# A change to a kernel

A Trainium2 kernel in raw Bass. Each change is traced through the code before it is run; then its result is given, and at the end why.

## The inputs

From the reference program:

~~~python
kernel_name = 'mk_adaln_d1_jaxref_r8_7e6d00'
_drawn_inputs = setup_inputs
def setup_inputs(seed: int=0):
    np.random.seed(seed)
    _w = jnp.asarray
    def _L0_attn_setup():
        import jax, jax.numpy as jnp
        import numpy as np
        B, S, D = (8, 256, 128)
        EPS = 1e-07
        def _loc_weights(steps):
            idx = jnp.arange(steps)
            location = jnp.abs(idx[None, :] - idx[:, None]).astype(jnp.float32)
            lw = 1.0 / (location + EPS) * (location != 0).astype(jnp.float32)
            return lw
        key = jax.random.key(seed)
        kx, kw = jax.random.split(key)
        x = jax.random.normal(kx, (B, S, D), dtype=jnp.float32)
        limit = float(np.sqrt(6.0 / (D + D)))
        W = jax.random.uniform(kw, (D, D), dtype=jnp.float32, minval=-limit, maxval=limit)
        b = jnp.zeros((D,), dtype=jnp.float32)
        return {'x': x, 'W': W, 'b': b}
    _L0_attn_in = _L0_attn_setup()
    def _L0_ffn_setup():
        import jax, jax.numpy as jnp
        import numpy as np
        D_MODEL, D_FF, N_EXPERTS, TOP_K = (128, 512, 8, 2)
        BATCH, SEQ = (2, 256)
        key = jax.random.key(seed)
        ks = jax.random.split(key, 10)
        s = 0.02
        return {'x': jax.random.normal(ks[0], (BATCH, SEQ, D_MODEL), jnp.float32), 'Wg': jax.random.normal(ks[1], (D_MODEL, N_EXPERTS), jnp.float32) * s, 'W1': jax.random.normal(ks[2], (N_EXPERTS, D_MODEL, D_FF), jnp.float32) * s, 'b1': jnp.zeros((N_EXPERTS, D_FF), jnp.float32), 'W2': jax.random.normal(ks[3], (N_EXPERTS, D_FF, D_MODEL), jnp.float32) * s, 'b2': jnp.zeros((N_EXPERTS, D_MODEL), jnp.float32), 'Ws1': jax.random.normal(ks[4], (D_MODEL, D_FF), jnp.float32) * s, 'bs1': jnp.zeros((D_FF,), jnp.float32), 'Ws2': jax.random.normal(ks[5], (D_FF, D_MODEL), jnp.float32) * s, 'bs2': jnp.zeros((D_MODEL,), jnp.float32)}
    _L0_ffn_in = _L0_ffn_setup()
    _L0_c = _w((lambda *s: np.random.randn(*s).astype(np.float32) * 0.05)(8, 128))
    _L0_wmod = _w((lambda *s: np.random.randn(*s).astype(np.float32) * 0.05)(128, 6 * 128) * 128 ** (-0.5))
    _d = {'L0_attn_x': _L0_attn_in['x'], 'L0_attn_W': _L0_attn_in['W'], 'L0_attn_b': _L0_attn_in['b'], 'L0_ffn_Wg': _L0_ffn_in['Wg'], 'L0_ffn_W1': _L0_ffn_in['W1'], 'L0_ffn_b1': _L0_ffn_in['b1'], 'L0_ffn_W2': _L0_ffn_in['W2'], 'L0_ffn_b2': _L0_ffn_in['b2'], 'L0_ffn_Ws1': _L0_ffn_in['Ws1'], 'L0_ffn_bs1': _L0_ffn_in['bs1'], 'L0_ffn_Ws2': _L0_ffn_in['Ws2'], 'L0_ffn_bs2': _L0_ffn_in['bs2'], 'L0_c': _L0_c, 'L0_wmod': _L0_wmod}
    _x0 = _d['L0_attn_x']
    _d['L0_attn_x'] = jax.random.normal(jax.random.fold_in(jax.random.key(seed), 1), (8, 1024, 128), dtype=_x0.dtype)
    del _x0
    return _d
def setup_inputs(seed=0):
    import zlib
    import numpy as np
    out = dict(_drawn_inputs(seed))
    spreads = {'L0_attn_b': (0.0, 0.8),
     'L0_ffn_b1': (0.0, 0.8),
     'L0_ffn_b2': (0.0, 0.462),
     'L0_ffn_bs1': (0.0, 0.8),
     'L0_ffn_bs2': (0.0, 0.336)}
    factors = {'L0_attn_W': 8.0,
     'L0_ffn_Wg': 2.872,
     'L0_ffn_W1': 5.207,
     'L0_ffn_W2': 4.073,
     'L0_ffn_Ws1': 3.706,
     'L0_ffn_Ws2': 2.849}
    for name, (base, spread) in spreads.items():
        noise = np.random.default_rng([zlib.crc32(name.encode()), seed]).standard_normal(out[name].shape)
        drawn = base * np.exp(spread * noise) if base else spread * noise
        out[name] = jnp.asarray(drawn.astype(out[name].dtype))
    for name, factor in factors.items():
        out[name] = (out[name] * factor).astype(out[name].dtype)
    return out
~~~

## The kernel

This version passes the check below. Parts that the changes do not touch are left out, as marked.

~~~python
from contextlib import ExitStack
import numpy as np
import concourse.bass as bass
from concourse import mybir
F32 = mybir.dt.float32
F32R = mybir.dt.float32r
I32 = mybir.dt.int32
U32 = mybir.dt.uint32
ALU = mybir.AluOpType
ACT = mybir.ActivationFunctionType
AX = mybir.AxisListType
P = 128
B, S, D = 8, 1024, 128
G = S // P
T = B * S
E, F = 8, 512
# ... lines 17 to 20 left out
SMALL = 256
K = TILE // P
# ... lines 23 to 27 left out
SPARE = E * REGION
# ... lines 29 to 34 left out
EPS_ATT = 1e-7
# ... lines 36 to 41 left out
AHEAD = 2 + (B - 2) // 2
# ... lines 43 to 55 left out
class Chain:
    def __init__(self, eng, sem, start):
        self.eng, self.sem, self.start, self.n = eng, sem, start, 0
    def __call__(self, ins, wait=True):
        ins.then_inc(self.sem, 1)
        self.n += 1
        if wait:
            self.eng.wait_ge(self.sem, self.now())
    def now(self):
        return self.start + self.n
def adaln_moe(nc, x, c_t, wmod, w_att, b_att, wg, packs, out):
    with ExitStack() as ctx:
        def sb(name, shape, dt=F32):
            return ctx.enter_context(nc.sbuf_tensor(name, shape, dt))
        def ps(name, shape):
            return ctx.enter_context(nc.psum_tensor(name, shape, F32))
        def sem(name):
            return ctx.enter_context(nc.semaphore(name))
# ... lines 74 to 80 stand in the diff
        minus_half = sb("minus_half", [P, B * G])
        expert_no = sb("expert_no", [P, G, E])
# ... lines 83 to 94 left out
        mod = sb("mod", [P, B, 5, D])
# ... lines 96 to 102 left out
        shift = sb("shift", [P, B * G])
        stats2 = sb("stats2", [P, G, 6])
# ... lines 105 to 115 stand in the diff
        normal = [a.rearrange("p (g d) -> p g d", g=G) for a in
                  (w_ring[:, PACK:PACK + NORMAL], w_ring[:, PACK + NORMAL:PACK + 2 * NORMAL], rows_all[:, 0:NORMAL])]
        work = sb("work", [P, 4 * S + 2 * G * ROW])
        prob = work[:, 0:4 * S].rearrange("p (t s) -> p t s", t=4)
        att_gate = work[:, 4 * S:5 * S].rearrange("p (b d) -> p b d", b=B)
        silu_b = work[:, 5 * S:6 * S].rearrange("p (b q) -> p b q", b=B)
        h_hi, h_lo, q_hi, q_lo = ([sb(f"{n}{i}", [D, S], F32R) for i in range(2)] for n in ("h_hi", "h_lo", "q_hi", "q_lo"))
        watt_hi = sb("watt_hi", [D, D], F32R)
        watt_lo = sb("watt_lo", [D, D], F32R)
        den = sb("den", [P, G])
        rden = sb("rden", [P, G])
        row_1 = sb("row_1", [P, G, ROW])
        last_1 = work[:, 4 * S:4 * S + G * ROW].rearrange("p (g r) -> p g r", g=G)
        last_2 = work[:, 4 * S + G * ROW:4 * S + 2 * G * ROW].rearrange("p (g r) -> p g r", g=G)
# ... lines 130 to 164 left out
        rows_1, rows_2 = (row_1, last_1), (row_2, last_2)
# ... lines 166 to 175 left out
        score = ps("score", [P, 4, 512])
        value = ps("value", [P, 3, 512])
# ... lines 178 to 185 stand in the diff
        shared_loaded = sem("shared_loaded")
        const_ready = sem("const_ready")
# ... lines 188 to 193 left out
        last_step = sem("last_step")
# ... lines 195 to 203 left out
        ln1_pool_step = sem("ln1_pool_step")
        ln1_rstd = sem("ln1_rstd")
# ... lines 206 to 211 stand in the diff
        h_hi_ready = sem("h_hi_ready")
        h_split = sem("h_split")
# ... lines 214 to 217 left out
        qt_ready = sem("qt_ready")
        score_ready = sem("score_ready")
# ... lines 220 to 226 stand in the diff
        rden_ready = sem("rden_ready")
        ln2_step = sem("ln2_step")
        ln2_moments = sem("ln2_moments")
        ln2_pool_step = sem("ln2_pool_step")
        ln2_rstd = sem("ln2_rstd")
        ln2_xhat = sem("ln2_xhat")
        ln2_mod_step = sem("ln2_mod_step")
        ln2_h = sem("ln2_h")
        second_rows = sem("second_rows")
        last_second = sem("last_second")
        h2t_ps_ready = sem("h2t_ps_ready")
# ... lines 238 to 245 left out
        rank_used = sem("rank_used")
        carried = sem("carried")
        slots_ready = sem("slots_ready")
        scattered = [sem(f"scattered{i}") for i in range(2)]
# ... lines 250 to 285 left out
        def wait(eng, on, count):
            if not isinstance(count, int) or count > 0:
                eng.wait_ge(on, count)
        def exists(b):
            return not isinstance(b, int) or 0 <= b < B
# ... lines 291 to 293 left out
        def wait_alone(eng, *waits):
            for on, v in waits:
                wait(eng, on, v)
                if not isinstance(v, int):
                    eng.sem_inc(places_passed, 1)
        @block.sync
        def _(sp):
# ... lines 301 to 315 left out
            for e in range(E):
                at = sp.value_load(pad_at[0:1, e:e + 1], min_val=0, max_val=SPARE - SMALL)
# ... lines 318 to 323 left out
            for par in range(2):
                sp.wait_ge(scattered[par], 16 * 2 * G * B // 2)
# ... lines 326 to 345 left out
            def store(i):
                b, half = fin_parts[i]
                sp.wait_ge(fin_ready, i + 1)
                at = slice(0, G) if half is None else slice(half * K, half * K + K)
                sp.dma_start(out_v[b, :, at.start * D:at.stop * D],
                             res[:, b * G + at.start:b * G + at.stop, :].rearrange("p g d -> p (g d)")).then_inc(stored, 16)
# ... lines 352 to 360 left out
        def _(pool):
            def rstd_1(b0, b1):
                pool.wait_ge(ln1_moments, b1)
                rs = rstd[:, b0 * G:b1 * G]
                nc.gpsimd.tensor_scalar(rs, moments[:, b0 * G:b1 * G, 1], EPS_LN, None, ALU.add).then_inc(ln1_pool_step, b1 - b0)
                pool.wait_ge(ln1_pool_step, b1)
                nc.gpsimd.tensor_tensor(rs, rs, minus_half[:, 0:(b1 - b0) * G], ALU.pow).then_inc(ln1_rstd, b1 - b0)
            step = Chain(pool, const_step, 0)
            nc.gpsimd.iota(lw_mask[:, :].rearrange("p (g q) -> p g q", q=P), pattern=[[1, 2 * G - 1], [G, P]],
# ... lines 370 to 381 stand in the diff
            step(nc.gpsimd.memset(ones[:, :], 1.0), wait=False)
            for rows in normal:
                step(nc.gpsimd.memset(rows[:, :, D:D + 1], 1.0), wait=False)
            pool.wait_ge(const_step, step.now())
            rstd_1(0, 1)
            step(nc.gpsimd.memset(carry[:, :], 0.0), wait=False)
            step(nc.gpsimd.memset(sums[:, :, :, :], 0.0), wait=False)
            for sums_of in prefix:
                step(nc.gpsimd.memset(sums_of[:, 0:G // 2, :], 0.0), wait=False)
            step(nc.gpsimd.iota(expert_no[:, :, :], pattern=[[0, G], [1, E]], base=0, channel_multiplier=0,
                                allow_small_or_imprecise_dtypes=True), wait=False)
            step(nc.gpsimd.iota(token_no[:, :], pattern=[[1, G]], base=0, channel_multiplier=G,
                                allow_small_or_imprecise_dtypes=True), wait=False)
            step(nc.gpsimd.iota(region_at[:, :], pattern=[[REGION, E]], base=0, channel_multiplier=0,
                                allow_small_or_imprecise_dtypes=True), wait=False)
            step(nc.gpsimd.iota(tile_no[:, :, :], pattern=[[1, LARGE_TILES], [0, E]], base=0, channel_multiplier=0,
                                allow_small_or_imprecise_dtypes=True), wait=False)
            step(nc.gpsimd.iota(pad_rows[:, :, D:D + 1].bitcast(I32), pattern=[[0, SMALL // P]], base=NOWHERE, channel_multiplier=0))
            nc.gpsimd.tensor_copy(carry[0:1, :], region_at[0:1, :]).then_inc(const_ready, 1)
            def modulation(b0, b1, start):
                pool.wait_ge(mod_evac, 2 * b1)
                step = Chain(pool, mod_step, start)
                for at in (0, 2):
                    shift_, scale = (mod[:, b0:b1, at + i, :] for i in range(2))
                    gate = att_gate[:, b0:b1, :] if at == 0 else mod[:, b0:b1, 4, :]
                    sz = half_sign[:, b0:b1, :]
                    step(nc.gpsimd.tensor_scalar(scale, scale, 1.0, None, ALU.add), wait=False)
                    step(nc.gpsimd.tensor_scalar(sz, gate, 0.0, -0.5, ALU.is_ge, ALU.add))
                    step(nc.gpsimd.tensor_tensor(gate, gate, sz, ALU.mult))
                    step(nc.gpsimd.tensor_scalar(gate, gate, 0.125, 4.0, ALU.max, ALU.mult))
                    step(nc.gpsimd.tensor_tensor(gate, gate, sz, ALU.mult))
                    if at == 0:
                        step(nc.gpsimd.tensor_tensor(scale, scale, gate, ALU.mult), wait=False)
                        step(nc.gpsimd.tensor_tensor(shift_, shift_, gate, ALU.mult))
                return start + step.n
            def add_shift(b):
                pool.wait_ge(ln1_xhat, b + 1)
# ... lines 419 to 438 stand in the diff
                                             (rows_1, rows_2)[k][b % 2][:, g, :], None).then_inc(scattered[b % 2], 16)
# ... lines 440 to 486 stand in the diff
                par, n = pos % RING, FRONT + CYCLE * i + pos
                if rows_of(pos) == TILE:
# ... lines 489 to 504 left out
        def _(act):
# ... lines 506 to 511 left out
            nc.scalar.activation(silu[:, :], c_sb[:, :], ACT.Exp, scale=-1.0).then_inc(silu_exp, 1)
            act.wait_ge(distance_ready, 1)
            nc.scalar.activation(lw[:, :], lw_mask[:, :], ACT.Abs).then_inc(distance_abs, 1)
            def modulation(n0, n1):
                for n in range(n0, n1):
                    act.wait_ge(mod_ps_ready, n + 1)
                    if n % 2 == 0:
                        nc.scalar.activation(att_gate[:, n // 2, :], value[:, n % 3, 2 * D:3 * D], ACT.Copy)
                        nc.scalar.activation(mod[:, n // 2, 0:2, :].rearrange("p m d -> p (m d)"),
                                             value[:, n % 3, 0:2 * D], ACT.Copy).then_inc(mod_evac, 1)
                    else:
                        nc.scalar.activation(mod[:, n // 2, 2:5, :].rearrange("p m d -> p (m d)"),
                                             value[:, n % 3, 0:3 * D], ACT.Copy).then_inc(mod_evac, 1)
# ... lines 525 to 531 stand in the diff
                                               scale=rstd[:, at:at + 1], bias=shift[:, at:at + 1])
                if g1 == G:
                    ins.then_inc(ln1_xhat, 1)
            def transposed(b, par, half, bank=misc[:, :]):
                wait_alone(act, (ht_ps_ready, 2 * b + half + 1))
                at = slice(half * 512, half * 512 + 512)
                nc.scalar.activation(h_f[half], bank, ACT.Identity,
                                     scale=mod_col[:, 2, bass.ds(b, 1)], bias=mod_col[:, 0, bass.ds(b, 1)]).then_inc(ht_ready, 1)
                act.wait_ge(ht_ready, 2 * b + half + 1)
                nc.scalar.activation(h_hi[par][:, at], h_f[half], ACT.Copy).then_inc(h_hi_ready, 1)
# ... lines 542 to 545 left out
            def weights(b, t):
                act.wait_ge(score_used, G * b + t + 1)
                nc.scalar.activation(prob[:, t % 4, :], prob[:, t % 4, :], ACT.Tanh).then_inc(tanh_done, 1)
                act.wait_ge(tanh_done, G * b + t + 1)
                nc.scalar.activation(prob[:, t % 4, :], prob[:, t % 4, :], ACT.Exp).then_inc(exp_done, 1)
            def second_copy(b):
                act.wait_ge(ln2_h, b + 1)
                nc.scalar.activation(rows_2[b % 2][:, :, 0:D], rows_1[b % 2][:, :, 0:D], ACT.Copy).then_inc(second_rows, 1)
            def stage_h2t(b, half, bank=misc[:, :]):
                act.wait_ge(h2t_ps_ready, 2 * b + half + 1)
                nc.scalar.activation(h2_t[:, b * S + half * 512:b * S + half * 512 + 512], bank, ACT.Identity,
                                     scale=mod_col[:, 3, b:b + 1], bias=mod_col[:, 1, b:b + 1]).then_inc(h2t_staged, 1)
            def gap_exponent(b):
                act.wait_ge(gap_ready, b + 1)
                nc.scalar.activation(gap_e[:, :], gap[:, :], ACT.Exp).then_inc(gap_exp, 1)
            def batch(b, par):
# ... lines 562 to 568 left out
                if exists(b - 2):
                    gap_exponent(b - 2)
# ... lines 571 to 575 left out
                if exists(b + 1):
                    transposed(b + 1, 1 - par, 1)
                weights(b, 2)
                if exists(b + 1):
# ... lines 580 to 583 left out
                if exists(b + 1):
                    queries(b + 1, 1 - par, 1)
                for part in ahead_2[1:2]:
                    normalise(b + 2, *part)
# ... lines 588 to 601 stand in the diff
                if b == 0:
                    normalise(b + 2)
# ... lines 604 to 614 left out
            def split_x(n, par, src):
                wait(act, up_ready, HALVES * (n - 1))
                rows = src.shape[-1]
                nc.scalar.activation(xt_hi[par][:, 0:rows], src, ACT.Copy).then_inc(x_hi_ready, 1)
# ... lines 619 to 628 left out
            def shared_rows(n):
                return h2_t[:, n * TILE:(n + 1) * TILE]
            act.wait_ge(shared_loaded, 16)
# ... lines 632 to 646 stand in the diff
            split_x(4, 0, shared_rows(4))
            relu(3, w_shared, 1)
            split_x(5, 1, shared_rows(5))
            gap_exponent(B - 1)
            act.wait_ge(h2t_staged, 2 * B)
            for n in range(4, FRONT):
                if 5 < n + 1 < FRONT:
                    split_x(n + 1, (n + 1) % 2, shared_rows(n + 1))
# ... lines 655 to 659 left out
            def expert_x(i, pos):
                act.wait_ge(xt_ps_ready, CYCLE * i + pos + 1)
                split_x(FRONT + CYCLE * i + pos, pos % 2, xt_ps[:, 0:rows_of(pos)])
# ... lines 663 to 695 left out
        def _(dve):
# ... lines 697 to 709 left out
            def shift_1(b0, b1):
                dve.wait_ge(ln1_rstd, b1)
                nc.vector.scalar_tensor_tensor(out=shift[:, b0 * G:b1 * G], in0=moments[:, b0 * G:b1 * G, 0], scalar=-1.0,
                                               in1=rstd[:, b0 * G:b1 * G], op0=ALU.mult, op1=ALU.mult).then_inc(ln1_ready, b1 - b0)
            def moments_2(b):
                moments_of(b, stats2, moments2, ln2_step, ln2_moments, (att_added, b + 1))
# ... lines 716 to 721 left out
            nc.vector.tensor_copy(silu_b[:, :, :], silu[:, :].rearrange("p (b o) -> p b o", o=1).to_broadcast([P, B, P])).then_inc(silu_ready, 1)
# ... lines 723 to 729 left out
            lw_chain(nc.vector.tensor_scalar(lw[:, :], lw[:, :], EPS_ATT, None, ALU.add))
            def location_weights(t):
                at = slice((G - 1 - t) * P, (G - t) * P)
                lw_chain(nc.vector.reciprocal(lw[:, at], lw[:, at]))
                lw_chain(nc.vector.scalar_tensor_tensor(out=lw[:, at], in0=lw_mask[:, at], scalar=0.0, in1=lw[:, at], op0=ALU.not_equal, op1=ALU.mult))
            def split_h(b, par, half):
                at = slice(half * 512, half * 512 + 512)
                dve.wait_ge(h_hi_ready, 2 * b + half + 1)
                nc.vector.tensor_tensor(h_lo[par][:, at], h_f[half], h_hi[par][:, at].bitcast(F32), ALU.subtract).then_inc(h_split, 1)
            def split_q(b, par, half, bank=misc[:, :]):
                at = slice(half * 512, half * 512 + 512)
                dve.wait_ge(q_hi_ready, 2 * b + half + 1)
                nc.vector.scalar_tensor_tensor(out=q_lo[par][:, at], in0=bank, scalar=batt_sb[:, 0:1], in1=q_hi[par][:, at].bitcast(F32),
                                               op0=ALU.add, op1=ALU.subtract).then_inc(qt_ready, 1)
            half_w = lw[:, (G - 1) * P:(G - 1) * P + S // 2], lw[:, (G - 1) * P + S // 2:(G - 1) * P + S]
            lw_chain(nc.vector.reciprocal(half_w[0], half_w[0]))
            dve.wait_ge(watt_hi_ready, 1)
            nc.vector.tensor_tensor(watt_lo[:, :], watt_sb[:, :], watt_hi[:, :].bitcast(F32), ALU.subtract).then_inc(watt_split, 1)
# ... lines 748 to 750 left out
            for half in range(2):
                split_q(0, 0, half, score[:, 2 + half, :])
# ... lines 753 to 764 stand in the diff
                ins.then_inc(ln2_xhat, 1)
            def weigh(b, t):
                if isinstance(b, int) and b == 0 and t > 0:
                    location_weights(t)
                dve.wait_ge(score_ready, G * b + t + 1)
                wait(dve, value_step, G * b + t - 3)
# ... lines 771 to 799 stand in the diff
                nc.vector.tensor_copy(logits[:, :, :].rearrange("p g e -> p (g e)"), misc[:, 0:G * E]).then_inc(logits_ready, 1)
                wait_alone(dve, (logits_ready, b + 1))
# ... lines 802 to 808 left out
                nc.vector.tensor_tensor(gap[:, :], top_v[:, :, 1], top_v[:, :, 0], ALU.subtract).then_inc(gap_ready, 1)
                return step
            def count_chosen(b, step):
                dve.wait_ge(route_step, step.now())
                step(nc.vector.tensor_copy(top_f[:, :, :], top_i[:, :, :]))
                step(nc.vector.tensor_tensor(hot_1[:, :, :], expert_no[:, :, :], top_f[:, :, 0:1].to_broadcast([P, G, E]), ALU.is_equal), wait=False)
                step(nc.vector.tensor_tensor(hot_2[:, :, :], expert_no[:, :, :], top_f[:, :, 1:2].to_broadcast([P, G, E]), ALU.is_equal))
                own = slice(G // 2, G // 2 + G)
                step(nc.vector.tensor_tensor(prefix[0][:, own, :], hot_1[:, :, :], hot_2[:, :, :], ALU.add))
                wait(dve, rank_ps_ready, b)
                for i in range(3):
                    to, by = prefix[1 - i % 2] if i < 2 else prefix[2], slice(G // 2 - 2 ** i, G // 2 + G - 2 ** i)
                    ins = nc.vector.tensor_tensor(to[:, own, :], prefix[i % 2][:, own, :], prefix[i % 2][:, by, :], ALU.add)
# ... lines 822 to 825 left out
            def take_ranks(b):
                dve.wait_ge(rank_ps_ready, b + 1)
                rank = misc[:, 0:E].rearrange("p (o e) -> p o e", o=1).to_broadcast([P, G, E])
                nc.vector.tensor_tensor(place[:, :, :], earlier[:, 0:G, :], rank, ALU.add).then_inc(rank_used, 1)
                nc.vector.tensor_tensor(carry[:, :], carry[:, :], earlier[:, G, :], ALU.add).then_inc(carried, 1)
            def assign(b):
                first_rows, other_rows = rows_1[b % 2], rows_2[b % 2]
                step = Chain(dve, route_step, ROUTE * b + CHOOSE)
                dve.wait_ge(rank_used, b + 1)
                dve.wait_ge(carried, b + 1)
                step(nc.vector.tensor_tensor(hot_1[:, :, :], hot_1[:, :, :], place[:, :, :], ALU.mult), wait=False)
                step(nc.vector.tensor_tensor(hot_2[:, :, :], hot_2[:, :, :], place[:, :, :], ALU.mult))
                step(nc.vector.tensor_reduce(slot_f[:, 0, :], hot_1[:, :, :], AX.X, ALU.add), wait=False)
                step(nc.vector.tensor_reduce(slot_f[:, 1, :], hot_2[:, :, :], AX.X, ALU.add))
                dve.wait_ge(gap_exp, b + 1)
                step(nc.vector.tensor_scalar(gap_1[:, :], gap_e[:, :], 1.0, None, ALU.add))
                step(nc.vector.reciprocal(w_first[:, :], gap_1[:, :]))
                step(nc.vector.tensor_tensor(w_second[:, :], w_first[:, :], gap_e[:, :], ALU.mult))
                dve.wait_ge(ln2_h, b + 1)
                step(nc.vector.tensor_copy(slot[b % 2][:, :, :], slot_f[:, :, :]), wait=False)
                step(nc.vector.tensor_copy(first_rows[:, :, D + 1], w_first[:, :]), wait=False)
                step(nc.vector.tensor_copy(other_rows[:, :, D + 1], w_second[:, :]), wait=False)
                step(nc.vector.tensor_copy(first_rows[:, :, D].bitcast(I32), token_no[:, :]), wait=False)
                step(nc.vector.tensor_scalar(other_rows[:, :, D].bitcast(I32), token_no[:, :], float(T), None, ALU.add))
                nc.vector.tensor_scalar(token_no[:, :], token_no[:, :], float(S), None, ALU.add).then_inc(slots_ready, 1)
                dve.wait_ge(slots_ready, b + 1)
                assert CHOOSE + step.n == ROUTE, step.n
            def split_x(n, par, src):
                dve.wait_ge(x_hi_ready, n + 1)
                rows = src.shape[-1]
                nc.vector.tensor_tensor(xt_lo[par][:, 0:rows], src, xt_hi[par][:, 0:rows].bitcast(F32), ALU.subtract).then_inc(x_split, 1)
            def split_w(m, par, w):
                dve.wait_ge(w_hi_ready, m + 1)
                nc.vector.tensor_tensor(w1_lo[par], w[:, 0:F], w1_hi[par].bitcast(F32), ALU.subtract).then_inc(w_split, 1)
            def batch(b, par):
                weigh(b, 0)
                if exists(b - 2):
# ... lines 863 to 865 left out
                if b == 1:
                    moments_1(AHEAD)
                    shift_1(3, AHEAD)
                weigh(b, 1)
                if exists(b - 2):
# ... lines 871 to 904 stand in the diff
                    moments_1(AHEAD + 2)
# ... lines 906 to 932 stand in the diff
                step(nc.vector.tensor_tensor(last_xhat[:, :, :], last_xhat[:, :, :], scale, ALU.mult))
                nc.vector.tensor_tensor(last_1[:, :, 0:D], last_xhat[:, :, :], shift_, ALU.add).then_inc(ln2_h, 1)
                nc.vector.tensor_tensor(last_2[:, :, 0:D], last_xhat[:, :, :], shift_, ALU.add).then_inc(last_second, 1)
            batches(dve, batch)
            def shared(n):
                par, half = n % 2, n % 2
                dve.wait_ge(down_ready, n + 1)
                step = Chain(dve, y_step, 2 * n)
                bias = w_shared[:, B2_AT:PACK].rearrange("p (o d) -> p o d", o=1).to_broadcast([P, K, D])
                step(nc.vector.tensor_tensor(tile_y[par][:, :, :], yacc[par].rearrange("p (k d) -> p k d", k=K), bias, ALU.add))
                gate = mod[:, n // 2:n // 2 + 1, 4, :].to_broadcast([P, K, D])
                step(nc.vector.tensor_tensor(tile_y[par][:, :, :], tile_y[par][:, :, :], gate, ALU.mult))
                r = res[:, (n // 2) * G + K * half:(n // 2) * G + K * half + K, :]
# ... lines 946 to 955 stand in the diff
            split_x(3, 1, shared_rows(3))
            last_rows()
            count_chosen(B - 1, choose(B - 1))
            split_x(4, 0, shared_rows(4))
            shared(1)
            take_ranks(B - 1)
            shared(2)
            dve.wait_ge(total_ps_ready, 1)
            step = Chain(dve, table_step, 0)
            step(nc.vector.tensor_tensor(count[:, :], misc[:, 0:E], region_at[:, :], ALU.subtract))
            nc.vector.tensor_tensor(pad_at[:, :], count[:, :], region_at[:, :], ALU.add).then_inc(counted, 1)
            assign(B - 1)
            split_x(5, 1, shared_rows(5))
            shared(3)
            own, before_ = slice(E // 2, E // 2 + E), slice(E // 2 - 1, E // 2 + E - 1)
            def tiles_up_to(kind, rows, size, rounding):
# ... lines 972 to 974 left out
                step(nc.vector.tensor_copy(sum_of[0][:, own], tiles_i[:, :]))
# ... lines 976 to 994 left out
            step(nc.vector.tensor_scalar(ends[:, own], ends[:, own], float(LARGE_TILES), None, ALU.min), wait=False)
# ... lines 996 to 999 left out
            step(nc.vector.scalar_tensor_tensor(out=row_at[:, 0:E], in0=rest[:, :], scalar=float(TILE), in1=region_at[:, :],
                                                op0=ALU.mult, op1=ALU.add), wait=False)
# ... lines 1002 to 1091 left out
            def add_last_shared(i):
# ... lines 1093 to 1100 left out
                nc.vector.tensor_tensor(z1, yacc[(i + 2) % RING].rearrange("p (k d) -> p k d", k=K), gate, ALU.mult).then_inc(y_evac, 1)
# ... lines 1102 to 1123 left out
        def _(pe):
# ... lines 1125 to 1141 left out
            def transpose_h(b, half, bank=misc):
# ... lines 1143 to 1145 left out
                if exists(b - 3):
                    pe.wait_ge(rank_used if half else logits_ready, b - 2)
                misc_rows(normal[b % 3], half, bank).then_inc(ht_ps_ready, 1)
# ... lines 1149 to 1153 left out
            def queries(b, par, half, bank=misc):
                pe.wait_ge(h_split, 2 * b + 1 + half)
                if bank is misc:
                    pe.wait_ge(ht_ready if not half else qt_ready, 2 * b + 2 - half)
                at = slice(half * 512, half * 512 + 512)
                product(bank[:, :], (watt_hi[:, :], watt_lo[:, :]), (h_hi[par][:, at], h_lo[par][:, at])).then_inc(qt_ps_ready, 1)
            def scores(b, par, t):
                if t == 0:
                    pe.wait_ge(qt_ready, 2 * b + 2)
                wait(pe, score_used, G * b + t - 1)
                keys = slice(t * P, (t + 1) * P)
                for half in range(2):
                    at = slice(half * 512, half * 512 + 512)
# ... lines 1167 to 1173 stand in the diff
                    c0 = (s % 3) * (D + 1)
                    ins = nc.tensor.matmul(value[:, s // 3, c0:c0 + D + 1], prob[:, t % 4, s * P:(s + 1) * P], normal[b % 3][:, t, :],
                                           start=(t == 0 and s % 3 == 0), stop=(t == G - 1), skip_group_check=True)
                ins.then_inc(value_step, 1)
            def transpose_h2(b, half, bank=misc, rows=xhat2):
                pe.wait_ge(ln2_xhat, b + 1)
                if half and bank is misc:
                    pe.wait_ge(h2t_staged, 2 * b + 1)
                misc_rows(rows, half, bank).then_inc(h2t_ps_ready, 1)
            def gate_logits(b):
                pe.wait_ge(h2t_staged, 2 * b + 2)
                for g in range(G):
                    ins = nc.tensor.matmul(misc[:, g * E:(g + 1) * E], h2_t[:, b * S + g * P:b * S + (g + 1) * P], wg_sb[:, :], start=True, stop=True)
                ins.then_inc(logits_ps_ready, 1)
            def ranks(b):
                pe.wait_ge(chosen_ready, b + 1)
                nc.tensor.matmul(misc[:, 0:E], before[:, :], earlier[:, G, :], start=True, stop=False)
                nc.tensor.matmul(misc[:, 0:E], ones[:, :], carry[:, :], start=False, stop=True).then_inc(rank_ps_ready, 1)
            def batch(b, par):
                scores(b, par, 0)
                if exists(b - 1):
# ... lines 1195 to 1200 left out
                if exists(b - 1):
                    values(b - 1, 1 - par, G - 1)
                if exists(b - 2):
                    if exists(b + 1):
                        pe.wait_ge(ht_ready, 2 * b + 3)
                    ranks(b - 2)
# ... lines 1207 to 1212 left out
                if exists(b + 1):
# ... lines 1214 to 1218 left out
                if exists(b + 1):
                    queries(b + 1, 1 - par, 0)
                scores(b, par, 4)
                values(b, par, 1)
# ... lines 1223 to 1243 stand in the diff
            modulation(0, 4)
            pe.wait_ge(watt_split, 1)
# ... lines 1246 to 1250 left out
            def up(n, m, x_par, w_par, rows=TILE, first=False):
                pe.wait_ge(w_split, m + 1)
                pe.wait_ge(x_split, n + 1)
                for c in range(C):
                    if not first and c % PART == 0:
                        pe.wait_ge(hidden_ready, HALVES * (n - 1) + c // PART + 1)
                    at = slice(c * P, (c + 1) * P)
                    ins = product(score[:, c, 0:rows], (w1_hi[w_par][:, at], w1_lo[w_par][:, at]),
# ... lines 1259 to 1276 left out
            def shared_up(n):
                up(n, 0, n % 2, 0, first=(n == 0))
# ... lines 1279 to 1286 stand in the diff
            pe.wait_ge(rank_used, B - 1)
            transpose_h2(B - 1, 0, misc, last_xhat)
            transpose_h2(B - 1, 1, xt_ps, last_xhat)
            shared_up(2)
            gate_logits(B - 1)
            shared_up(3)
            shared_down(2)
            ranks(B - 1)
# ... lines 1295 to 1366 left out
~~~

## The check

Each version is built for the chip and then run in the instruction-level simulator with its race detector on. The run must end, and the outputs must be finite and agree with the reference within bounds. A version can fail by a data race, a semaphore race, a deadlock, NaN or inf, wrong values, a read of memory that it has not written, or a refusal by the build. The simulator fills memory that was never written with NaN and refuses most reads of bytes that still belong to an earlier tile. The race detector takes semaphore waits and drains, with what follows from them, as order. Queue order serves between TensorE's matmuls and transposes, except in the row-tile case below; on another engine it does not order a compute instruction's write after an earlier compute instruction's read, whatever the distance. It also counts as data races, when nothing orders them, two engines on one PSUM bank and 32-partition quadrant, reads included; two matmuls from different row tiles of one tiling mode into one bank and quadrant; and two Pool instructions in which different Q7 cores both read or both write the same 16 partitions, the cores being counted from each operand's start partition. A wait on an engine's compute instruction covers its earlier compute instructions. Most reads of SBUF or PSUM bytes last written under another tensor's name are refused, padding included.

## Change 1, to the kernel above

~~~diff
--- before.py
+++ after.py
@@ -74,7 +74,6 @@
         rows_x = nc.dram_tensor("rows_x", [X_ROWS, ROW], F32).ap()
         rows_z = nc.dram_tensor("rows_z", [Z_ROWS, D], F32).ap()
         ident = sb("ident", [P, P])
-        offdiag = sb("offdiag", [P, P])
         before = sb("before", [P, P])
         ones = sb("ones", [P, P])
         lw = sb("lw", [P, (2 * G - 1) * P])
@@ -105,11 +104,11 @@
         moments2 = sb("moments2", [P, G, 2])
         rstd2 = sb("rstd2", [P, G])
         NORMAL, ROWS = G * (D + 1), G * ROW
-        rows_all = sb("rows_all", [P, NORMAL + S + ROWS + S])
+        rows_all = sb("rows_all", [P, NORMAL + S + ROWS + NORMAL])
         last_xhat = rows_all[:, 0:S].rearrange("p (g d) -> p g d", g=G)
         xhat2 = rows_all[:, NORMAL:NORMAL + S].rearrange("p (g d) -> p g d", g=G)
         row_2 = rows_all[:, NORMAL + S:NORMAL + S + ROWS].rearrange("p (g r) -> p g r", g=G)
-        attended = rows_all[:, NORMAL + S + ROWS:NORMAL + S + ROWS + S].rearrange("p (g d) -> p g d", g=G)
+        others = rows_all[:, NORMAL + S + ROWS:NORMAL + S + ROWS + NORMAL].rearrange("p (g d) -> p g d", g=G)
         w_exp = [w_ring[:, i * PACK:(i + 1) * PACK] for i in range(RING)]
         w_exp += [rows_all[:, i * PACK:(i + 1) * PACK] for i in range(CYCLE - RING)]
         half_sign = xhat2
@@ -178,8 +177,6 @@
         misc = ps("misc", [P, 512])
         yacc = [value[:, 0, :], value[:, 1, :], misc[:, :]]
         xt_ps = value[:, 2, :]
-        def value_at(s):
-            return value[:, s // 3, (s % 3) * (D + 1):(s % 3) * (D + 1) + D]
         cond_loaded = sem("cond_loaded")
         small_loaded = sem("small_loaded")
         x_in = [sem(f"x_in{i}") for i in range(3)]
@@ -206,6 +203,7 @@
         ln1_ready = sem("ln1_ready")
         ln1_xhat = sem("ln1_xhat")
         shift_added = sem("shift_added")
+        att_scaled = sem("att_scaled")
         att_added = sem("att_added")
         ht_ps_ready = sem("ht_ps_ready")
         ht_ready = sem("ht_ready")
@@ -220,7 +218,6 @@
         score_used = sem("score_used")
         tanh_done = sem("tanh_done")
         exp_done = sem("exp_done")
-        prob_ready = sem("prob_ready")
         value_step = sem("value_step")
         value_used = sem("value_used")
         att_step = sem("att_step")
@@ -370,12 +367,9 @@
                            base=-(G - 1), channel_multiplier=-G, allow_small_or_imprecise_dtypes=True).then_inc(distance_ready, 1)
             step(nc.gpsimd.memset(minus_half[:, :], -0.5), wait=False)
             step(nc.gpsimd.memset(ident[:, :], 0.0), wait=False)
-            step(nc.gpsimd.memset(offdiag[:, :], 1.0), wait=False)
             step(nc.gpsimd.memset(before[:, :], 1.0), wait=False)
             step(nc.gpsimd.memset(pad_rows[:, :, :], 0.0))
             step(nc.gpsimd.affine_select(out=ident[:, :], in_=ident[:, :], compare_op=ALU.not_equal, fill=1.0,
-                                         base=0, pattern=[[-1, P]], channel_multiplier=1), wait=False)
-            step(nc.gpsimd.affine_select(out=offdiag[:, :], in_=offdiag[:, :], compare_op=ALU.not_equal, fill=0.0,
                                          base=0, pattern=[[-1, P]], channel_multiplier=1), wait=False)
             step(nc.gpsimd.affine_select(out=before[:, :], in_=before[:, :], compare_op=ALU.is_gt, fill=0.0,
                                          base=0, pattern=[[1, P]], channel_multiplier=-1), wait=False)
@@ -419,20 +413,20 @@
                 r = res[:, b * G:b * G + G, :]
                 nc.gpsimd.tensor_tensor(r, r, mod[:, b:b + 1, 0, :].to_broadcast([P, G, D]), ALU.add).then_inc(shift_added, 1)
             def rstd_2(b):
-                wait_alone(pool, (ln2_moments, b + 1))
+                pool.wait_ge(ln2_moments, b + 1)
                 nc.gpsimd.tensor_scalar(rstd2[:, :], moments2[:, :, 1], EPS_LN, None, ALU.add).then_inc(ln2_pool_step, 1)
                 pool.wait_ge(ln2_pool_step, b + 1)
                 nc.gpsimd.tensor_tensor(rstd2[:, :], rstd2[:, :], minus_half[:, 0:G], ALU.pow).then_inc(ln2_rstd, 1)
             def expert_rows(b):
                 pool.wait_ge(ln2_xhat, b + 1)
-                pool.wait_ge(h2t_ps_ready, 2 * b + 2)
                 wait(pool, scattered[b % 2], 16 * 2 * G * (b // 2))
                 wait(pool, second_rows, b - 1)
                 scale = mod[:, b:b + 1, 3, :].to_broadcast([P, G, D])
                 shift_ = mod[:, b:b + 1, 2, :].to_broadcast([P, G, D])
-                nc.gpsimd.tensor_tensor(xhat2[:, :, :], xhat2[:, :, :], scale, ALU.mult).then_inc(ln2_mod_step, 1)
+                to = rows_1[b % 2][:, :, 0:D]
+                nc.gpsimd.tensor_tensor(to, xhat2[:, :, :], scale, ALU.mult).then_inc(ln2_mod_step, 1)
                 pool.wait_ge(ln2_mod_step, b + 1)
-                nc.gpsimd.tensor_tensor(rows_1[b % 2][:, :, 0:D], xhat2[:, :, :], shift_, ALU.add).then_inc(ln2_h, 1)
+                nc.gpsimd.tensor_tensor(to, to, shift_, ALU.add).then_inc(ln2_h, 1)
             def scatter(b, m):
                 k, g = m // G, m % G
                 nc.gpsimd.indirect_dma_start(rows_x[:, :], bass.IndirectOffsetOnAxis(ap=slot[b % 2][:, k, g:g + 1], axis=0),
@@ -440,47 +434,46 @@
             def scatter_step(b, m, at):
                 pool.wait_ge(score_used, at + 1)
                 scatter(b, m)
-                if b % 2:
-                    pool.wait_ge(prob_ready, at)
                 scatter(b, m + 1)
-            LATE = 3
+            SOON = 3
             def batch(b, par):
-                if exists(b - 2):
-                    expert_rows(b - 2)
                 if b == 0:
                     rstd_1(2, 3)
                     modulation(2, B, done)
                     rstd_1(3, AHEAD)
-                if exists(b + 1):
+                    add_shift(1)
+                if exists(b - 3):
+                    for i in range(SOON, G):
+                        if 2 * i == G:
+                            pool.wait_ge(second_rows, b - 2)
+                        scatter_step(b - 3, 2 * i, G * b + (i - SOON) * 3 // (G - SOON))
+                if exists(b - 2):
+                    pool.wait_ge(slots_ready, b - 1)
+                    for i in range(SOON):
+                        scatter_step(b - 2, 2 * i, G * b + 3 + i)
+                if 0 < b < B - 1:
                     add_shift(b + 1)
-                if exists(b - 3):
-                    for i in range(LATE):
-                        scatter_step(b - 3, 2 * (G - LATE + i), G * b + 1 + i)
-                if exists(b - 1):
                     rstd_2(b - 1)
-                if b == 1:
-                    rstd_1(AHEAD, B)
-                if exists(b - 2):
-                    wait_alone(pool, (slots_ready, b - 1))
-                    for i in range(G - LATE):
-                        if 2 * i == G:
-                            wait_alone(pool, (second_rows, b - 1))
-                        scatter_step(b - 2, 2 * i, G * b + LATE + i)
+                    if b == 1:
+                        rstd_1(AHEAD, B)
+                    expert_rows(b - 1)
+                if b == B - 1:
+                    rstd_2(b - 1)
+                    scatter_step(b - 2, 2 * SOON, G * b + 6)
             rstd_1(1, 2)
             done = modulation(0, 1, 0)
             add_shift(0)
             done = modulation(1, 2, done)
             batches(pool, batch)
-            expert_rows(B - 2)
-            for i in range(LATE):
-                scatter(B - 3, 2 * (G - LATE + i))
-                scatter(B - 3, 2 * (G - LATE + i) + 1)
+            pool.wait_ge(second_rows, B - 2)
+            for m in range(G, 2 * G):
+                scatter(B - 3, m)
             rstd_2(B - 1)
             for b, second, copies in ((B - 2, second_rows, B - 1), (B - 1, last_second, 1)):
-                wait_alone(pool, (slots_ready, b + 1))
+                pool.wait_ge(slots_ready, b + 1)
                 for m in range(G):
                     scatter(b, m)
-                wait_alone(pool, (second, copies))
+                pool.wait_ge(second, copies)
                 for m in range(G, 2 * G):
                     scatter(b, m)
             def send(i, pos, paced=True):
@@ -525,7 +518,7 @@
             def normalise(b, g0=0, g1=G):
                 if g0 == 0:
                     act.wait_ge(ln1_ready, b + 1)
-                    wait(act, value_step, G * (b - 2))
+                    wait(act, value_used, b - 2)
                 for g in range(g0, g1):
                     at = b * G + g
                     ins = nc.scalar.activation(normal[b % 3][:, g, 0:D], res[:, at, :], ACT.Identity,
@@ -588,14 +581,18 @@
                 weights(b, 4)
                 if exists(b - 2):
                     second_copy(b - 2)
+                if b == B - 1:
+                    stage_h2t(b - 1, 0)
                 weights(b, 5)
                 if exists(b - 1):
-                    stage_h2t(b - 1, 0)
+                    stage_h2t(b - 1, 1 if b == B - 1 else 0)
                 for part in ahead_2[2:3]:
                     normalise(b + 2, *part)
                 weights(b, 6)
-                if exists(b - 1):
+                if exists(b - 1) and b < B - 1:
                     stage_h2t(b - 1, 1)
+                if b == B - 1:
+                    second_copy(b - 1)
                 for part in ahead_2[3:4]:
                     normalise(b + 2, *part)
                 weights(b, 7)
@@ -632,15 +629,14 @@
             act.wait_ge(h2t_staged, 2 * B - 2)
             split_w(0, w_shared)
             split_x(0, 0, shared_rows(0))
+            gap_exponent(B - 2)
             act.wait_ge(score_ready, G * B)
             split_x(1, 1, shared_rows(1))
-            gap_exponent(B - 2)
             act.wait_ge(value_step, G * B)
             relu(0, w_shared, 0)
             split_x(2, 0, shared_rows(2))
             relu(1, w_shared, 1)
             split_x(3, 1, shared_rows(3))
-            second_copy(B - 2)
             stage_h2t(B - 1, 0)
             stage_h2t(B - 1, 1, xt_ps)
             relu(2, w_shared, 0)
@@ -753,12 +749,12 @@
             at = slice((G - 1) * P, (G - 1) * P + S)
             lw_chain(nc.vector.scalar_tensor_tensor(out=lw[:, at], in0=lw_mask[:, at], scalar=0.0, in1=lw[:, at], op0=ALU.not_equal, op1=ALU.mult))
             dve.wait_ge(const_ready, 1)
-            nc.vector.memset(den[:, :], 0.0)
             shift_1(1, 2)
             def normalise_2(b, to=xhat2):
                 dve.wait_ge(ln2_rstd, b + 1)
                 if to is xhat2:
                     wait(dve, ln2_h, b)
+                    wait(dve, h2t_ps_ready, 2 * b)
                 for g in range(G):
                     ins = nc.vector.tensor_scalar(to[:, g, :], res[:, bass.ds(b * G + g, 1), :].rearrange("p o d -> p (o d)"),
                                                   moments2[:, g, 0:1], rstd2[:, g:g + 1], ALU.subtract, ALU.mult)
@@ -771,29 +767,28 @@
                 at = (G - 1 - t) * P
                 nc.vector.tensor_tensor(prob[:, t % 4, :].rearrange("p (h n) -> p h n", h=2), score[:, 2 * (t % 2):2 * (t % 2) + 2, :],
                                         lw[:, at:at + S].rearrange("p (h n) -> p h n", h=2), ALU.mult).then_inc(score_used, 1)
-            def clear_diagonal(b, t):
-                dve.wait_ge(exp_done, G * b + t + 1)
-                own = prob[:, t % 4, t * P:(t + 1) * P]
-                nc.vector.tensor_tensor(own, own, offdiag[:, :], ALU.mult).then_inc(prob_ready, 1)
             def attend(b):
                 dve.wait_ge(value_step, G * b + G)
-                step = Chain(dve, att_step, b)
                 for i in range(3):
                     n = min(3, G - 3 * i)
-                    col = value[:, i, 0:n * (D + 1)].rearrange("p (s d) -> p s d", d=D + 1)[:, :, D]
-                    ins = nc.vector.tensor_scalar(den[:, 3 * i:3 * i + n], col, EPS_ATT, None, ALU.add)
-                step(ins)
+                    sums_of = value[:, i, 0:n * (D + 1)].rearrange("p (s d) -> p s d", d=D + 1)
+                    ins = nc.vector.tensor_tensor(others[:, 3 * i:3 * i + n, :], sums_of, normal[b % 3][:, 3 * i:3 * i + n, :], ALU.subtract)
+                ins.then_inc(value_used, 1)
+            def scale_attended(b):
+                dve.wait_ge(value_used, b + 1)
+                step = Chain(dve, att_step, b)
+                step(nc.vector.tensor_scalar(den[:, :], others[:, :, D], EPS_ATT, None, ALU.add))
                 nc.vector.reciprocal(rden[:, :], den[:, :]).then_inc(rden_ready, 1)
                 dve.wait_ge(rden_ready, b + 1)
+                for g in range(G):
+                    ins = nc.vector.scalar_tensor_tensor(out=others[:, g, 0:D], in0=others[:, g, 0:D], scalar=rden[:, g:g + 1], in1=mod[:, b, 1, :],
+                                                         op0=ALU.mult, op1=ALU.mult)
+                ins.then_inc(att_scaled, 1)
+            def add_attended(b):
+                dve.wait_ge(att_scaled, b + 1)
                 dve.wait_ge(shift_added, b + 1)
-                for g in range(G):
-                    ins = nc.vector.scalar_tensor_tensor(out=attended[:, g, :], in0=value_at(g), scalar=rden[:, g:g + 1], in1=mod[:, b, 1, :],
-                                                         op0=ALU.mult, op1=ALU.mult)
-                ins.then_inc(value_used, 1)
-            def add_attended(b):
-                dve.wait_ge(value_used, b + 1)
                 r = res[:, b * G:b * G + G, :]
-                nc.vector.tensor_tensor(r, r, attended[:, :, :], ALU.add).then_inc(att_added, 1)
+                nc.vector.tensor_tensor(r, r, others[:, :, 0:D], ALU.add).then_inc(att_added, 1)
             def choose(b):
                 dve.wait_ge(logits_ps_ready, b + 1)
                 step = Chain(dve, route_step, ROUTE * b)
@@ -871,34 +866,35 @@
                     take_ranks(b - 2)
                 if exists(b - 1):
                     attend(b - 1)
-                clear_diagonal(b, 0)
                 weigh(b, 2)
+                if exists(b - 1):
+                    scale_attended(b - 1)
                 if exists(b + 1):
                     split_h(b + 1, 1 - par, 0)
-                clear_diagonal(b, 1)
                 weigh(b, 3)
                 if exists(b + 1):
                     split_h(b + 1, 1 - par, 1)
-                if exists(b - 1):
-                    add_attended(b - 1)
-                    moments_2(b - 1)
+                if exists(b - 2):
+                    assign(b - 2)
                 if exists(b + 1):
                     split_q(b + 1, 1 - par, 0)
                 if b == 0:
                     moments_1(3)
                 if b == 1:
                     moments_1(AHEAD + 1)
-                clear_diagonal(b, 2)
                 weigh(b, 4)
-                if exists(b - 2):
-                    assign(b - 2)
+                if exists(b - 1):
+                    add_attended(b - 1)
+                    moments_2(b - 1)
                 if exists(b + 1):
                     split_q(b + 1, 1 - par, 1)
-                clear_diagonal(b, 3)
+                if b == B - 1:
+                    normalise_2(b - 1)
                 weigh(b, 5)
-                clear_diagonal(b, 4)
-                if exists(b - 1):
+                if 0 < b < B - 1:
                     normalise_2(b - 1)
+                if b == B - 1:
+                    rows_before_last()
                 if b == 0:
                     moments_1(4)
                 if b == 1:
@@ -906,27 +902,35 @@
                 if b == 0:
                     shift_1(2, 3)
                 weigh(b, 6)
-                clear_diagonal(b, 5)
                 weigh(b, 7)
-                clear_diagonal(b, 6)
                 if b == 1:
                     shift_1(AHEAD, B)
-                clear_diagonal(b, G - 1)
                 if not exists(b + 1):
                     split_w(0, 0, w_shared)
                     split_x(0, 0, shared_rows(0))
-                    split_x(1, 1, shared_rows(1))
                 if exists(b - 1):
                     route_chain[b - 1] = choose(b - 1)
             route_chain = {}
             def shared_rows(n):
                 return h2_t[:, n * TILE:(n + 1) * TILE]
+            def rows_before_last():
+                b = B - 2
+                dve.wait_ge(ln2_xhat, b + 1)
+                dve.wait_ge(scattered[b % 2], 16 * 2 * G * (b // 2))
+                dve.wait_ge(second_rows, b - 1)
+                step = Chain(dve, last_step, 0)
+                to = rows_1[b % 2][:, :, 0:D]
+                scale = mod[:, b:b + 1, 3, :].to_broadcast([P, G, D])
+                shift_ = mod[:, b:b + 1, 2, :].to_broadcast([P, G, D])
+                step(nc.vector.tensor_tensor(to, xhat2[:, :, :], scale, ALU.mult))
+                dve.wait_ge(ln2_h, b)
+                nc.vector.tensor_tensor(to, to, shift_, ALU.add).then_inc(ln2_h, 1)
             def last_rows():
                 dve.wait_ge(ln2_xhat, B)
                 dve.wait_ge(h2t_ps_ready, 2 * B)
                 dve.wait_ge(score_ready, G * B)
                 dve.wait_ge(scattered[1], 16 * 2 * G * (B // 2 - 1))
-                step = Chain(dve, last_step, 0)
+                step = Chain(dve, last_step, 1)
                 scale = mod[:, B - 1:B, 3, :].to_broadcast([P, G, D])
                 shift_ = mod[:, B - 1:B, 2, :].to_broadcast([P, G, D])
                 dve.wait_ge(ln2_h, B - 1)
@@ -946,10 +950,12 @@
                 nc.vector.tensor_tensor(r, r, tile_y[par][:, :, :], ALU.add).then_inc(y_evac, 1)
             count_chosen(B - 2, route_chain[B - 2])
             attend(B - 1)
+            split_x(1, 1, shared_rows(1))
+            take_ranks(B - 2)
+            assign(B - 2)
+            scale_attended(B - 1)
             add_attended(B - 1)
             moments_2(B - 1)
-            take_ranks(B - 2)
-            assign(B - 2)
             normalise_2(B - 1, last_xhat)
             split_x(2, 0, shared_rows(2))
             shared(0)
@@ -1167,7 +1173,7 @@
                     ins = product(score[:, 2 * (t % 2) + half, :], (h_hi[par][:, keys], h_lo[par][:, keys]), (q_hi[par][:, at], q_lo[par][:, at]))
                 ins.then_inc(score_ready, 1)
             def values(b, par, t):
-                pe.wait_ge(prob_ready, G * b + t + 1)
+                pe.wait_ge(exp_done, G * b + t + 1)
                 if t == 0:
                     wait(pe, value_used, b)
                 for s in range(G):
@@ -1223,21 +1229,25 @@
                 if exists(b + 1):
                     queries(b + 1, 1 - par, 1)
                 scores(b, par, 5)
+                if b == B - 1:
+                    pe.wait_ge(rank_used, b - 1)
+                    transpose_h2(b - 1, 0)
                 values(b, par, 2)
+                if b == B - 1:
+                    transpose_h2(b - 1, 1)
                 scores(b, par, 6)
                 values(b, par, 3)
-                if exists(b - 1):
-                    if exists(b + 1):
-                        pe.wait_ge(qt_ready, 2 * b + 4)
-                    else:
-                        pe.wait_ge(rank_used, b - 1)
+                if 0 < b < B - 1:
+                    pe.wait_ge(qt_ready, 2 * b + 4)
                     transpose_h2(b - 1, 0)
+                elif b == B - 1:
+                    gate_logits(b - 1)
                 values(b, par, 4)
-                if exists(b - 1):
+                if 0 < b < B - 1:
                     transpose_h2(b - 1, 1)
                 scores(b, par, 7)
                 values(b, par, 5)
-                if exists(b - 1):
+                if 0 < b < B - 1:
                     gate_logits(b - 1)
             for half in range(2):
                 transpose_h(0, half, score[:, half, :])
@@ -1279,8 +1289,8 @@
             def shared_down(n):
                 down(n, w_shared, n % 2, first=(n < 2))
             shared_up(0)
+            ranks(B - 2)
             shared_up(1)
-            ranks(B - 2)
             pe.wait_ge(value_used, B)
             shared_down(0)
             shared_down(1)
~~~

### Trace

1. Diff in order.
   - Removes `offdiag` and `attended`. Adds `others` ([P, G, D+1], tail of `rows_all`). Removes `value_at` and `prob_ready`. Adds `att_scaled`.
   - Pool setup: the `offdiag` memset and select go.
   - `rstd_2`: plain wait. `expert_rows`: drops the `h2t_ps_ready` wait and writes `rows_1` instead of `xhat2`.
   - `scatter_step` and Pool `batch`: new order, `SOON = 3`, a separate arm for b == B-1. The Pool tail changes.
   - ACT: `normalise` waits on `value_used`; `stage_h2t`, `second_copy` and `gap_exponent` move near the end.
   - DVE: the `den` memset goes; `normalise_2` gains an `h2t_ps_ready` wait; `clear_diagonal` goes; `attend` is split into `attend` and `scale_attended`; `assign`, `add_attended` and `normalise_2` move; `rows_before_last` is new.
   - PE: `values` waits on `exp_done`; the last batch's `transpose_h2`, `gate_logits` and `ranks` move.

2. Space: `rows_all` grows by NORMAL - S = 8*129 - 1024 = 8 floats, 32 bytes a partition. `offdiag` gives back 512 bytes. This closes.

3. Is the diagonal still removed? `lw` is zero there through `ALU.not_equal`, so the weight is exp(tanh(0)) = 1. `attend` computes `sums_of` minus `normal[b % 3]`, whose column D is 1. Query block g and normal row g hold the same tokens, so this takes out exactly the diagonal term, and the denominator loses 1 the same way. Shapes are [P, n, 129] on both sides, with one PSUM input and SBUF output on VectorE, which the Trainium skill's PSUM page allows. The values agree.

4. Can ACT overwrite `normal` while `attend` reads it? `normalise(b)` now waits `value_used >= b - 2`, which covers `attend(b-3)`, the last reader of that slot of three. `attend` itself reads after `value_step` reaches G*b+G, and PE had read the same rows. The column-D memsets precede `const_ready`, on which DVE waits. Closed.

5. `others` is reused on DVE: `attend(b)` writes it after `add_attended(b-1)` read it. `moments_2(b-1)` is passed `(att_added, b)` to wait on and stands between them. `rden` is rewritten only after `att_scaled` was awaited, and `den` only after `rden_ready`. All eight columns of `den` are written in one instruction, so the lost memset is not needed.

6. `scale_attended` reads `mod[:, b, 1, :]` before the `shift_added` wait, which used to come first. Who orders Pool's `modulation` write? `shift_1(2, 3)` in DVE batch 0 waits `ln1_rstd` 3, from `rstd_1(2, 3)`, issued after modulation of batches 0 and 1. `shift_1(3, AHEAD)` in DVE batch 1, ahead of `attend(0)`, waits `ln1_rstd` 5, issued after `modulation(2, B, done)`. Every read is covered.

7. `expert_rows` no longer alters `xhat2`, so PE and Pool both merely read it. The next writer, `normalise_2(b)`, waits `ln2_h` b and the new `h2t_ps_ready` 2*b. The in-place second op waits `ln2_mod_step`. Rows of the earlier same-parity batch are freed by the `scattered` wait: for batch 2, 16*2*8*1 = 256, which is batch 0's sixteen scatters.

8. Middle trip, b = 4, Pool. Scatters of batch 1, m = 6..15, wait `score_used` 33, 33, 34, 34, 35. Then `slots_ready` 3 from `assign(2)`, after DVE's `weigh(4, 3)`. Scatters of batch 2 wait 36, 37, 38. Count 38 is `weigh(4, 5)`. Then `rstd_2(3)` follows. On DVE, `normalise_2(3)` stands after `weigh(4, 5)` under `if 0 < b < B - 1`. So DVE produces 38 before it needs `ln2_rstd`. This trip flows.

9. Last trip, b = 7. On DVE the order is `weigh(b, 4)`, `add_attended(6)`, `moments_2(6)`, then `if b == B - 1: normalise_2(b - 1)`, and only then `weigh(b, 5)`. `normalise_2(6)` begins with `dve.wait_ge(ln2_rstd, b + 1)`, so 7. Who gives the seventh increment? Pool's `rstd_2` runs once in each of batches 1 to 6, for 0 to 5: six increments. The seventh is `rstd_2(6)` in Pool's batch 7.

10. Where does Pool issue it? In batch 7 `exists(b - 2)` holds, so the loop `for i in range(SOON): scatter_step(b - 2, 2 * i, G * b + 3 + i)` comes first. `scatter_step` starts with `pool.wait_ge(score_used, at + 1)`. With G*b = 56 the waits are 60, 61 and 62. `weigh` increments `score_used` once per t, giving 56 + t + 1: `weigh(7, 3)` makes 60, `weigh(7, 4)` makes 61, `weigh(7, 5)` makes 62. The arm `if b == B - 1: rstd_2(b - 1)` stands after this loop.

11. So Pool waits for 62, which `weigh(7, 5)` gives. `weigh(7, 5)` stands behind `normalise_2(6)` on DVE's in-order queue, and that waits for Pool's `rstd_2(6)`. Could another increment fill 62 or the seventh `ln2_rstd`? ACT's `weights(b, t)` waits G*b + t + 1 on the same semaphore, which fits one increment per `weigh`. `rstd_2` is the sole printed source of `ln2_rstd`, and the Pool tail's `rstd_2(B - 1)` is later still. The waits form a cycle with two edges and no timing choice.

12. Is anything met earlier? `values` waits `exp_done`, the last writer of `prob`, and `weigh` still waits `value_step` before reusing a slot. `assign(b-2)`, now earlier, waits `gap_exp` and `ln2_h`, whose producer ran in the previous Pool batch. `second_copy(b-2)` also follows `ln2_h`. No unordered pair appears in batches 0 to 6. The left-out ACT lines 562 to 583 hold the first `normalise` part; nothing printed puts it in conflict.

13. Weighing: the steady batches look sound, and `rows_before_last` is never reached. The last batch stops on every schedule, with DVE at `ln2_rstd` 7 and Pool at `score_used` 62. The forecast is a deadlock.

Verdict before the run: it deadlocks (chance of passing: 4 in 100).

### Result

The version deadlocked.

~~~text
DeadlockException: Deadlock detected!
simulate(): machine quiescent with 49 timeline(s) still parked — deadlock:
  core 0 I-1308: parked on SemWait { wait: SyncWait { sync_type: semaphore, id: 140, ant_name: Some("score_used"), wait_mode: sem_ge_imm, wait_value: Some(62), wait_reg: None }, receive_overhead_ns: 8 }
  core 0 I-2170: parked on SemWait { wait: SyncWait { sync_type: semaphore, id: 156, ant_name: Some("h2t_ps_ready"), wait_mode: sem_ge_imm, wait_value: Some(13), wait_reg: None }, receive_overhead_ns: 8 }
  core 0 I-3722: parked on SemWait { wait: SyncWait { sync_type: semaphore, id: 150, ant_name: Some("ln2_rstd"), wait_mode: sem_ge_imm, wait_value: Some(7), wait_reg: None }, receive_overhead_ns: 11 }
[cut]
~~~

## Trying a fix

Steps 9 to 11 found this: the message parks `score_used` at 62 (Pool) and `ln2_rstd` at 7 (DVE); `h2t_ps_ready` 13 is ACT's stage of batch 6, downstream. `rstd_2(6)` must precede the third scatter wait, keeping DVE's early `normalise_2(6)`.

~~~diff
--- before.py
+++ after.py
@@ -451,4 +451,6 @@
                     pool.wait_ge(slots_ready, b - 1)
                     for i in range(SOON):
+                        if b == B - 1 and i == SOON - 1:
+                            rstd_2(b - 1)
                         scatter_step(b - 2, 2 * i, G * b + 3 + i)
                 if 0 < b < B - 1:
@@ -459,5 +461,4 @@
                     expert_rows(b - 1)
                 if b == B - 1:
-                    rstd_2(b - 1)
                     scatter_step(b - 2, 2 * SOON, G * b + 6)
             rstd_1(1, 2)
~~~

Pool now needs only `score_used` 61, from `weigh(7, 4)`, before `rstd_2(6)`; `moments_2(6)` follows that `weigh` without needing Pool again, so 62 and 63 can come. Counts and space stay unchanged. The new risk is code never reached before: `rows_before_last`, the early transposes and the moved tail. Their printed waits have earlier producers, and batch 4's scatters all precede the 768 wait. Left-out weight loads remain a smaller risk. Chance of passing: 86 in 100.

The patched version passed the check.

The run confirms that the cycle is gone and that the last batch completes; it was not run on a chip. The patch cures the fault and keeps the early `normalise_2(6)`. It gives up the third scatter pair's place ahead of `rstd_2(6)`. "Pool now needs only `score_used` 61" is too narrow: `pool.wait_ge(slots_ready, b - 1)` and the `ln2_moments` wait come first too. The forecast's remark on weight loads guessed at left-out lines.

## Why change 1 failed

The rule comes from the code: two in-order queues each wait for an increment queued behind the other's wait. No timing breaks that, so a chip would hang too (not run). Before the change, Pool's batch 7 ran `rstd_2(b - 1)` ahead of the b - 2 scatters, its earlier scatters waited for at most 60, and `normalise_2` followed `weigh(b, 5)`.

The trace in hindsight. The forecast of the failing version was right, and steps 9 to 11 decided it. The counts of step 8 hold when recounted: batch 4 waits 33, 33, 34, 34, 35, then 36, 37, 38, and `weigh(4, 5)` gives 32 + 5 + 1 = 38.

Step 12 rested on a guess about left-out ACT lines for the first `normalise` part. The questions of steps 3 to 7 and step 12 concern lines that the patch leaves alone, and the patched version passes, so they are settled for the simulator. The failing run itself never reached `rows_before_last`; the patched version's run does.

To carry over. When a change moves a wait earlier, or the increment that another engine waits for later, on an in-order queue, check what the producer's engine waits for ahead of producing, with that batch's semaphore counts. Do this for each special arm too, since a steady batch that flows says nothing about it.
